# A change to a kernel

A Trainium2 kernel in raw Bass. Each change is traced through the code before it is run; then its result is given, and at the end why.

## The inputs

From the reference program:

~~~python
kernel_name = 'mk_prb_d1_jaxref_r8_68d156'
~~~

The reference program's inputs, by name, type and shape:

~~~text
L0_attn_x: float32 [8, 512, 128]
L0_attn_Wq: float32 [128, 128]
L0_attn_Wv: float32 [128, 128]
L0_attn_Wc: float32 [128, 128]
L0_attn_identity: float32 [128]
L0_attn_W_lh: float32 [128, 128]
L0_attn_W_rh: float32 [128, 128]
L0_ffn_theta: float32 [128, 128]
L0_ffn_phi: float32 [128, 128]
L0_ffn_theta_noise: float32 [128, 128]
L0_ffn_phi_noise: float32 [128, 128]
~~~

## The kernel

This version passes the check below. Parts that the changes do not touch are left out, as marked.

~~~python
from contextlib import ExitStack
import math
import concourse.bass as bass
from concourse import mybir
ALU = mybir.AluOpType
ACT = mybir.ActivationFunctionType
F32 = mybir.dt.float32
BF16 = mybir.dt.bfloat16
I32 = mybir.dt.int32
LN_EPS = 1e-5
RMS_EPS = 1e-6
# ... lines 12 to 19 stand in the diff
TWO_PI_C = 2.0 * math.pi - TWO_PI_A - TWO_PI_B
ROUND = 12582912.0
SIN_MAX = 3.1415925
LN_ITER = 1
def bass_layer(nc, x, Wq, Wv, Wc, identity, W_lh, W_rh, theta, phi, theta_noise, phi_noise, out):
    B, T, C = x.shape
    P = C
    NCHUNK = T // STEPS
    BANK = 512
# ... lines 29 to 60 stand in the diff
            return ctx.enter_context(nc.sbuf_tensor(name, shape, dt))
        def sem(name):
            return ctx.enter_context(nc.semaphore(name))
        bank = [ctx.enter_context(nc.psum_tensor(f"bank{i}", [P, BANK], F32)) for i in range(8)]
        X = sb("X", [P, STEPS, C])
        XN = sb("XN", [P, STEPS, C])
        XF = sb("XF", [P, STEPS, C])
        OUT = sb("OUT", [P, STEPS, C])
        XNT = sb("XNT", [P, STEPS * P])
        VT = sb("VT", [P, STEPS * P])
        UZ = sb("UZ", [P, STEPS // 2 * 3, PITCH])
        W = sb("W", [P, PITCH])
# ... lines 73 to 75 left out
        EDGE = [sb(f"EDGE{i}", [P, B, NCHUNK]) for i in range(2)]
        DIAG = sb("DIAG", [P, P])
        SQE = sb("SQE", [P, PITCH])
# ... lines 79 to 81 left out
        RT = sb("RT", [P, STEPS])
        RINV = sb("RINV", [P, STEPS])
        EINV = sb("EINV", [P, 1])
        EINV2 = sb("EINV2", [P, 1])
        REND = sb("REND", [P, 1])
        RSTART = sb("RSTART", [P, 1])
        SHIFTED = sb("SHIFTED", [P, P])
# ... lines 89 to 92 left out
        SIZE2 = sb("SIZE2", [P, P])
# ... lines 94 to 102 left out
        WQ = sb("WQ", [P, P])
        WV = sb("WV", [P, P])
        WC = sb("WC", [P, P])
        WVT = sb("WVT", [P, P])
        WCT = sb("WCT", [P, P])
        MNT = sb("MNT", [P, 2, P])
        M = sb("M", [P, P])
        O2T = sb("O2T", [P, P])
        OL = sb("OL", [P, P])
        WP = [sb(f"WP{m}", [P, P]) for m in range(2)]
        PX = [sb(f"PX{m}", [P, P]) for m in range(2)]
        PXT = [[sb(f"PXT{m}_{par}", [P, P]) for m in range(2)] for par in range(2)]
# ... lines 115 to 119 left out
        ROOT_OF_ONE = sb("ROOT_OF_ONE", [P, 2])
        H0 = sb("H0", [P, 1])
# ... lines 122 to 127 stand in the diff
        NOISE = sb("NOISE", [P, 2, P])
        TURN = sb("TURN", [P, 2, P])
        CS = sb("CS", [P, 2 * P])
# ... lines 131 to 133 left out
        x_view = x.rearrange("b (k j) c -> (b k) j c", j=STEPS)
        out_view = out.rearrange("b (k j) c -> (b k) j c", j=STEPS)
        names = """wp_loaded w_loaded h0_loaded ang_loaded ones_ready consts_ready ident_ready id15_ready
            polar_ss polar_tot polar_nrm polar_inv polar_nre wp_transposed w_transposed wt_copied
# ... lines 138 to 143 stand in the diff
            shift_placed e0_placed size2_done tol_ready
# ... lines 145 to 147 left out
        S = {n: sem(n) for n in names}
        x_loaded = [sem(f"x_loaded{b}") for b in range(BATCHES)]
        pxt_copied = [sem(f"pxt_copied{m}") for m in range(2)]
        w_ready, ss_ready, r_ready = sem("w_ready"), sem("ss_ready"), sem("r_ready")
        t_done, wt_ready = sem("t_done"), sem("wt_ready")
# ... lines 153 to 155 left out
        einv_ready, diag_ready = sem("einv_ready"), sem("diag_ready")
        rend_ready, shifted, start_ready = sem("rend_ready"), sem("shifted"), sem("start_ready")
        OT = PXT[POLAR_ITERS % 2]
        GRAM, NEXT, NEXTT, PRE = bank[0:2], bank[2:4], bank[4:6], bank[6:8]
# ... lines 160 to 165 stand in the diff
            return buf[:, :, 1:NCHUNK]
        def edge(buf):
            return buf[:, :, :].rearrange("p b k -> p (b k)")
        def ends(ap):
# ... lines 170 to 188 stand in the diff
                sp.wait_ge(S["out_done"], last)
                sp.dma_start(out_view[:, first:last, :], OUT[:, first:last, :]).then_inc(S["stored"], 16)
# ... lines 191 to 193 left out
            with sp.If(more > 0):
                sp.wait_ge(S["redo_out"], (NCHUNK - 1) * STEPS)
# ... lines 196 to 198 left out
        def further_passes(eng, starts, one_step, ended):
            eng.wait_ge(S["flag_ready"], 1)
            more = eng.value_load(FLAG[0:1, 0:1], min_val=0, max_val=1)
            with eng.If(more > 0):
                starts()
                with eng.Fori(1, NCHUNK) as p:
                    one_step(p, 0)
                    with eng.Fori(1, STEPS) as j:
# ... lines 207 to 212 stand in the diff
        def _(pool):
            pool.memset(IDENT[:, :], 0.0).then_inc(S["ident_ready"], 1)
            pool.wait_ge(S["ident_ready"], 1)
            pool.affine_select(out=IDENT[:, :], in_=IDENT[:, :], compare_op=ALU.not_equal, fill=1.0, base=0,
                               pattern=[[-1, P]], channel_multiplier=1).then_inc(S["ident_ready"], 1)
            for src, dst in ((theta, ANG[:, 0, :]), (phi, ANG[:, 1, :]),
# ... lines 219 to 232 stand in the diff
                    pool.wait_ge(S["ffn_root"], f - 1)
                pool.tensor_tensor(FS[:, f % 2, :, :], FSQ[:, f % 2, :, 0:P], FSQ[:, f % 2, :, P:2 * P],
                                   ALU.add).then_inc(S["ffn_sum"], 1)
            def ffn_added(f):
# ... lines 237 to 254 stand in the diff
                    pool.wait_ge(wt_ready, m + 2)
# ... lines 256 to 258 left out
                    wt = WTM[m % 2]
# ... lines 260 to 265 stand in the diff
            further_passes(pool, lambda: None, again, lambda p: None)
        @block.scalar
        def _(act):
            act.dma_start(WP[1][:, :], W_rh).then_inc(S["wp_loaded"], 16)
            act.wait_ge(S["ones_ready"], 1)
# ... lines 271 to 285 stand in the diff
                    act.copy(PXT[it % 2][1][:, :], NEXTT[1][:, 0:P]).then_inc(pxt_copied[1], 1)
                if it < POLAR_ITERS - 1:
                    rows_normalised(it - LN_ITER - 3, 2)
# ... lines 289 to 297 stand in the diff
                if it == POLAR_ITERS - 2:
                    rows_normalised(it - LN_ITER - 2, 2)
                b = it - LN_ITER - 3
                if 0 <= b < BATCHES - 1:
                    xt_copied(b)
                if it == POLAR_ITERS - 2:
                    act.wait_ge(S["turn_d"], 1)
# ... lines 305 to 349 stand in the diff
                    act.wait_ge(S["ffn_sum"], f - 1)
                act.activation(FSQ[:, f % 2, :, :], FB[f % 2][:, :].rearrange("p (a c) -> p a c", a=2),
                               ACT.Square).then_inc(S["ffn_sq"], 1)
            def ffn_root(f):
                act.wait_ge(S["ffn_sum"], f + 1)
# ... lines 355 to 364 stand in the diff
                    act.wait_ge(mid_ready, m + 1)
                    act.activation(SQM[:, 0:E], WMID[:, 0:E], ACT.Square, accum_out=SSM[:, 0:1]).then_inc(ssm_ready, 1)
# ... lines 367 to 381 stand in the diff
                act.wait_ge(S["redo_ss"], redone(p, j) + 1)
                act.activation(RT[:, bass.ds(j, 1)], SSE[:, 0:1], ACT.Sqrt, scale=1.0 / C).then_inc(S["redo_r"], 1)
            further_passes(act, lambda: None, again, lambda p: None)
        @block.vector
        def _(dve):
            dve.memset(ONES[:, :], 1.0).then_inc(S["ones_ready"], 1)
# ... lines 388 to 390 left out
            for b in (YB, PB):
                dve.memset(b[:, P:E], 0.0).then_inc(S["eps_ready"], 1)
            dve.memset(UZ[:, :, P:E], EPS_COL).then_inc(S["eps_ready"], 1)
# ... lines 394 to 437 left out
            def place_h0():
                dve.wait_ge(S["h0_loaded"], 16)
                dve.wait_ge(S["edge_init"], 2)
                for i in range(2):
                    dve.tensor_scalar(EDGE[i][:, :, 0:1], EDGE[i][:, :, 0:1], H0[:, 0:1], None,
                                      ALU.add).then_inc(S["h0_placed"], 1)
            def place_shift():
                dve.memset(SHIFTED[:, :], 0.0).then_inc(S["shift_placed"], 1)
                dve.wait_ge(S["shift_placed"], 1)
                dve.tensor_copy(split(SHIFTED[:, :])[:, :, 1:NCHUNK],
                                ends(IDENT[:, :])).then_inc(S["shift_placed"], 1)
            def place_e0():
                dve.tensor_reduce(E0COL[:, :], split(IDENT[:, :])[:, :, 0], mybir.AxisListType.X,
                                  ALU.add).then_inc(S["e0_placed"], 1)
            def weights_transposed():
# ... lines 453 to 477 stand in the diff
            dve.wait_ge(S["id15_ready"], 1)
            for it in range(POLAR_ITERS):
                for m in range(2):
                    dve.wait_ge(S["gram_done"], it * 2 + m + 1)
                    dve.scalar_tensor_tensor(out=PP[m][:, :], in0=GRAM[m][:, 0:P], scalar=-0.5,
                                             in1=IDENT15[:, :], op0=ALU.mult, op1=ALU.add).then_inc(S["pp_done"], 1)
                    if it and m == 0 or it == POLAR_ITERS - 1:
                        dve.wait_ge(S["px_transposed"], it * 2 - 1 + m)
                        dve.tensor_copy(PXT[it % 2][m][:, :], NEXTT[m][:, 0:P]).then_inc(pxt_copied[m], 1)
                if it == 1:
# ... lines 488 to 497 left out
                row_stats(it - LN_ITER)
                if it == 2:
                    angles_shifted()
                if it == 3:
                    turns()
                if it == POLAR_ITERS - 4:
                    turns_rounded()
                if it == POLAR_ITERS - 3:
                    turns_off(1, TWO_PI_B)
                if it == POLAR_ITERS - 2:
                    turns_off(2, TWO_PI_C)
# ... lines 509 to 527 stand in the diff
                        dve.wait_ge(S["pv_done"], step_of(s) - 3)
# ... lines 529 to 541 stand in the diff
            def mid_norm(m):
                dve.wait_ge(mid_ready, m + 1)
                dve.tensor_tensor_reduce(out=SQM[:, 0:E], in0=WMID[:, 0:E], in1=WMID[:, 0:E], scale=1.0,
# ... lines 545 to 550 stand in the diff
            def end(m, j):
                dve.wait_ge(pre_ready, m + 1)
                dve.wait_ge(rm_ready, m + 1)
                dve.scalar_tensor_tensor(out=W[:, 0:E], in0=UZ[:, uz(j + 1), 0:E], scalar=RT[:, j:j + 1],
                                         in1=PB[:, 0:E], op0=ALU.mult, op1=ALU.add).then_inc(w_ready, 1)
            def mid_transposed(m, j):
                dve.wait_ge(tm_done, j // 2 + 1)
                if j >= 4:
                    dve.wait_ge(S["pv_done"], j - 3)
# ... lines 560 to 566 stand in the diff
                dve.wait_ge(S["rinv_done"], j // 2 + 1)
# ... lines 568 to 585 stand in the diff
                end(m, j)
                if j:
                    written(j - 1)
# ... lines 589 to 595 stand in the diff
                    dve.tensor_scalar(DIAG[:, :], IDENT[:, :], RINV[:, STEPS - 3:STEPS - 2], None,
                                      ALU.mult).then_inc(diag_ready, 1)
# ... lines 598 to 604 stand in the diff
                              ALU.subtract).then_inc(S["diff_done"], 1)
            dve.wait_ge(S["diff_done"], 1)
            dve.tensor_tensor(DIFF2[:, :], DIFF[:, :], DIFF[:, :], ALU.mult).then_inc(S["diff2_done"], 1)
# ... lines 608 to 613 left out
            def end_normalised(n):
                j = STEPS - 1
                dve.tensor_scalar(DIAG[:, :], IDENT[:, :], RINV[:, j:j + 1], None, ALU.mult).then_inc(S["redo_diag"], 1)
# ... lines 617 to 639 left out
        def _(pe):
            def keep_warm(n):
                for _ in range(n):
                    pe.matmul(bank[4][:, 0:P], ONES[:, :], ONES[:, :], start=True, stop=True)
            def fill(n):
                for _ in range(n):
                    pe.matmul(FILL[:, 0:P], ONES16[:, :], ONES16[:, :], start=True, stop=True)
# ... lines 647 to 649 left out
            pe.matmul(PRE[0][:, 0:2], ONES[:, :], SSW[:, :], start=True, stop=True).then_inc(S["polar_tot"], 1)
            pe.wait_ge(S["ident_ready"], 2)
            for m in range(2):
# ... lines 653 to 671 stand in the diff
                    pe.matmul(GRAM[m][:, 0:P], PX[m][:, :], PX[m][:, :], start=True,
                              stop=True).then_inc(S["gram_done"], 1)
                if it:
                    for m in range(2):
                        pe.transpose(NEXTT[m][:, 0:P], PX[m][:, :], IDENT[:, :]).then_inc(S["px_transposed"], 1)
                if it == 1:
                    pe.wait_ge(S["w_loaded"], 3 * 16)
# ... lines 679 to 739 stand in the diff
                if f >= 2:
                    pe.wait_ge(S["ffn_sq"], f - 1)
                for i in range(2):
                    last = pe.matmul(FB[f % 2][:, i * 2 * P:(i + 1) * 2 * P], XNT[:, tile(2 * f + i)], CS[:, :],
# ... lines 744 to 799 stand in the diff
            pe.matmul(YB[0:1, 0:P], MINUS_TOL2[:, :], SIZE2[:, :], start=True, stop=False)
            pe.wait_ge(S["diff2_done"], 1)
            pe.matmul(YB[0:1, 0:P], ONES[:, 0:1], DIFF2[:, :], start=False, stop=True).then_inc(S["same_tot"], 1)
            def end_normalised(n):
                pe.wait_ge(S["redo_diag"], n)
                pe.matmul(TB[:, 0:P], W[:, 0:P], DIAG[:, :], start=True, stop=True).then_inc(S["redo_end"], 1)
# ... lines 806 to 838 left out
~~~

## The check

Each version is built for the chip and then run in the instruction-level simulator with its race detector on. The run must end, and the outputs must be finite and agree with the reference within bounds. A version can fail by a data race, a semaphore race, a deadlock, NaN or inf, wrong values, a read of memory that it has not written, or a refusal by the build. The simulator fills memory that was never written with NaN and refuses most reads of bytes that still belong to an earlier tile.

## Change 1, to the kernel above

~~~diff
--- before.py
+++ after.py
@@ -12,8 +12,8 @@
 NORM_EPS = 1e-8
 POLAR_ITERS = 12
 STEPS = 32
-FIRST = 25
-GUESS_PASSES = 2
+WINDOW = 6
+DECAY = 0.75
 TOL = 2e-5
 TWO_PI_A = 6.28125
 TWO_PI_B = 0.0019350051879882812
@@ -29,32 +29,24 @@
     BT = BANK // P
     BATCHES = STEPS // BT
     STORES = (4, 8, 12, 16, 20, 24, 28, 30, 32)
-    assert P == 128 and B * NCHUNK == P and FIRST % 2 == 1
+    assert P == 128 and B * NCHUNK == P and WINDOW == 6
     E = P + 1
     PITCH = P + 2
     EPS_COL = math.sqrt(RMS_EPS * C)
-    MOVES = [(j, p) for p in range(GUESS_PASSES + 1) for j in range(0 if p else FIRST + 1, STEPS, 2)]
+    ORDER = [BATCHES - 1, BATCHES - 2, *range(BATCHES - 2)]
+    MOVES = [*range(0, STEPS, 2)] * 2
     LAST = len(MOVES)
-    GUESSES = LAST - STEPS // 2
+    GUESSES = LAST // 2
     def step_of(s):
-        return MOVES[s - 1][0] + 1 if s else FIRST
+        return MOVES[s - 1] + 1
     def ends_pass(s):
-        return s > 0 and step_of(s) == STEPS - 1
+        return s % GUESSES == 0
     def bounds_before(s):
         return sum(ends_pass(i) for i in range(s))
     CHECK = bounds_before(LAST)
-    FIRST_PAIR = FIRST // 2
-    PAIRS = [*range(FIRST_PAIR + 1, STEPS // 2), *range(FIRST_PAIR + 1)]
     def uz(j):
         return (j // 2) * 3 + (2 if j % 2 else 0)
-    def pair_width(q):
-        return 2 if q == FIRST_PAIR else 3
-    PAIRS_A = {0: (1, 2, 3), 1: (5, 6), 2: (8, 9)}
-    PAIRS_B = {0: (4,), 1: (7,), 2: (10,), 3: (11,), 4: (12,), 5: (13,), 6: (14,), 7: (15,)}
-    FFN_A = {m: m - 3 for m in range(3, 3 + STEPS // 2)}
-    V_A = {10: 2, 11: 4, 12: 6, 13: 8, 14: 10}
-    V_B = {8: 0, 9: 1, 10: 3, 11: 5, 12: 7, 13: 9, 14: 11, 15: 12, 16: 13, 17: 14, 18: 15}
-    assert GUESSES == 19
+    AHEAD = 2
     ctx = ExitStack()
     with ctx:
         def sb(name, shape, dt=F32):
@@ -122,6 +114,10 @@
         IDENT = sb("IDENT", [P, P])
         IDENT15 = sb("IDENT15", [P, P])
         ONES = sb("ONES", [P, P])
+        WM = sb("WM", [P, 2, P])
+        WN = sb("WN", [P, P])
+        WO2T = sb("WO2T", [P, P])
+        WSUM = sb("WSUM", [P, 2, P])
         ONES16 = sb("ONES16", [P, P], BF16)
         EPS_LN = sb("EPS_LN", [P, 1])
         ANG = sb("ANG", [P, 2, P])
@@ -138,6 +134,7 @@
             gram_done pp_done next_done px_transposed px_copied ol_done ol_copied
             stats_done mv_done sd_done rstd_done shift_done xn_act xn_pool xt_done xt_copied
             mt_done mt_copied m_done m_copied o2_done o2_copied nt_done nt_copied
+            wm_done wm_copied wn_done wn_copied wo2_done wo2_copied wsum_done wsum_copied
             u_first u_first_copied uz_done uz_copied v_done v_copied
             ang_sum turn_a turn_b turn_c turn_d cs_done
             ffn_done ffn_sq ffn_sum ffn_root xf_done h0_placed edge_init eps_ready
@@ -160,6 +157,8 @@
         YB, PB, TB, FILL = bank[0:4]
         FB, PJ = bank[4:6], bank[6:8]
         OUT_BANKS, TM = bank[4:7], bank[7]
+        WB, SB, VB = bank[7], bank[6], bank[3]
+        WSUMS = [WB[:, 0:P], FB[1][:, 0:P], WB[:, 0:P]]
         def split(ap):
             return ap.rearrange("p (b k) -> p b k", b=B)
         def edge_new(buf):
@@ -170,19 +169,19 @@
             return split(ap)[:, :, 0:NCHUNK - 1]
         def tile(j):
             return slice(j * P, (j + 1) * P)
-        def state(s):
-            return W if s else UZ[:, uz(FIRST), :]
         def stationary(s):
             return edge(EDGE[bounds_before(s) % 2]) if ends_pass(s) else WT[s % 2][:, :]
         def norm_of(s):
+            if s == 0:
+                return ONES[:, 0:1]
             return RSTART[:, 0:1] if ends_pass(s) else RT[:, step_of(s):step_of(s) + 1]
         block = ctx.enter_context(nc.Block())
         @block.sync
         def _(sp):
             sp.dma_start(WP[0][:, :], W_lh).then_inc(S["wp_loaded"], 16)
-            for b in range(BATCHES):
+            for i, b in enumerate(ORDER):
                 sp.dma_start(X[:, b * BT:(b + 1) * BT, :], x_view[:, b * BT:(b + 1) * BT, :]).then_inc(x_loaded[b], 16)
-                if b == 1:
+                if i == 1:
                     for src, dst in ((Wv, WV), (Wc, WC), (Wq, WQ)):
                         sp.dma_start(dst[:, :], src).then_inc(S["w_loaded"], 16)
             for first, last in zip((0, *STORES), STORES):
@@ -207,6 +206,8 @@
                         one_step(p, j)
                     ended(p)
             eng.end_ifs()
+        def xt_bank(i):
+            return i % 2 if i < BATCHES - 1 else 0
         def redone(p, j):
             return p * STEPS + (j - STEPS)
         @block.gpsimd
@@ -219,14 +220,11 @@
                              (theta_noise, NOISE[:, 0, :]), (phi_noise, NOISE[:, 1, :])):
                 pool.dma_start(dst, src).then_inc(S["ang_loaded"], 16)
             pool.dma_start(H0[:, :], identity.rearrange("(c a) -> c a", a=1)).then_inc(S["h0_loaded"], 16)
-            for b in range(BATCHES):
-                pool.wait_ge(S["rstd_done"], b + 1)
+            for i, b in enumerate(ORDER):
+                pool.wait_ge(S["rstd_done"], i + 1)
                 for t in (b * BT, b * BT + 3):
                     pool.tensor_scalar(XN[:, t, :], X[:, t, :], MV[:, t, 0:1], RSTD[:, t:t + 1],
                                        ALU.subtract, ALU.mult).then_inc(S["xn_pool"], 1)
-            def end_scaled(e):
-                pool.wait_ge(einv_ready, e + 1)
-                pool.tensor_scalar(DIAG[:, :], IDENT[:, :], EINV[:, 0:1], None, ALU.mult).then_inc(diag_ready, 1)
             def ffn_sum(f):
                 pool.wait_ge(S["ffn_sq"], f + 1)
                 if f >= 2:
@@ -237,18 +235,11 @@
                 pool.wait_ge(S["ffn_root"], f + 1)
                 pool.tensor_tensor(XF[:, 2 * f:2 * f + 2, :], X[:, 2 * f:2 * f + 2, :], FR[:, f % 2, :, :],
                                    ALU.add).then_inc(S["xf_done"], 1)
-            end_scaled(0)
             for f in range(STEPS // 2):
-                if f == FFN_A[GUESSES - 1]:
-                    end_scaled(1)
                 ffn_sum(f)
                 if f:
                     ffn_added(f - 1)
-            ffn_added(STEPS // 2 - 1)
-            pool.wait_ge(wt_ready, GUESSES + 1)
-            pool.tensor_tensor(SIZE2[:, :], edge(EDGE[(CHECK + 1) % 2]), edge(EDGE[(CHECK + 1) % 2]),
-                               ALU.mult).then_inc(S["size2_done"], 1)
-            pool.wait_ge(S["v_copied"], BATCHES)
+            pool.wait_ge(S["v_copied"], 2 * BATCHES)
             for j in range(STEPS):
                 m = GUESSES + j // 2
                 if j % 2:
@@ -260,6 +251,11 @@
                 if j >= 4:
                     pool.wait_ge(S["y_done"], j - 3)
                 pool.tensor_tensor(PV[:, j % 4, :], VT[:, tile(j)], wt[:, :], ALU.mult).then_inc(S["pv_done"], 1)
+                if j == 1:
+                    ffn_added(STEPS // 2 - 1)
+                if j == 3:
+                    pool.tensor_tensor(SIZE2[:, :], edge(EDGE[(CHECK + 1) % 2]), edge(EDGE[(CHECK + 1) % 2]),
+                                       ALU.mult).then_inc(S["size2_done"], 1)
             def again(p, j):
                 pool.wait_ge(S["redo_wt"], redone(p, j) + 1)
                 pool.tensor_tensor(PV[:, 0, :], VT[:, bass.ds(j * P, P)], WT[0][:, :], ALU.mult).then_inc(S["redo_pv"], 1)
@@ -271,15 +267,16 @@
             act.activation(ROOT_OF_ONE[:, 0:1], ONES[:, 0:1], ACT.Sqrt)
             act.wait_ge(S["polar_tot"], 1)
             act.activation(NRM[:, :], PRE[0][:, 0:2], ACT.Sqrt).then_inc(S["polar_nrm"], 1)
-            def rows_normalised(b, k):
-                if 0 <= b < BATCHES:
-                    act.wait_ge(S["shift_done"], b + 1)
-                    t = b * BT + k
+            def rows_normalised(i, k):
+                if 0 <= i < BATCHES:
+                    act.wait_ge(S["shift_done"], i + 1)
+                    t = ORDER[i] * BT + k
                     act.activation(XN[:, t, :], X[:, t, :], ACT.Identity, bias=SHIFT[:, t:t + 1],
                                    scale=RSTD[:, t:t + 1]).then_inc(S["xn_act"], 1)
-            def xt_copied(b):
-                act.wait_ge(S["xt_done"], b + 1)
-                act.copy(XNT[:, b * BANK:(b + 1) * BANK], PRE[b % 2][:, :]).then_inc(S["xt_copied"], 1)
+            def xt_copied(i):
+                b = ORDER[i]
+                act.wait_ge(S["xt_done"], i + 1)
+                act.copy(XNT[:, b * BANK:(b + 1) * BANK], PRE[xt_bank(i)][:, :]).then_inc(S["xt_copied"], 1)
             for it in range(POLAR_ITERS):
                 if 0 < it < POLAR_ITERS - 1:
                     act.wait_ge(S["px_transposed"], it * 2)
@@ -289,9 +286,10 @@
                     for m in range(2):
                         act.wait_ge(S["next_done"], it * 2 + m + 1)
                         act.copy(PX[m][:, :], NEXT[m][:, 0:P]).then_inc(S["px_copied"], 1)
-                b = it - LN_ITER - 1
-                if 0 <= b < BATCHES:
-                    act.wait_ge(S["mv_done"], (b + 1) * BT)
+                i = it - LN_ITER - 1
+                if 0 <= i < BATCHES:
+                    b = ORDER[i]
+                    act.wait_ge(S["mv_done"], (i + 1) * BT)
                     act.activation(SD[:, b * BT:(b + 1) * BT], MV[:, b * BT:(b + 1) * BT, 1:2], ACT.Sqrt,
                                    bias=EPS_LN[:, :]).then_inc(S["sd_done"], 1)
                 rows_normalised(it - LN_ITER - 2, 1)
@@ -305,45 +303,39 @@
                     act.activation(CS[:, :], ANG[:, :, :].rearrange("p a c -> p (a c)"),
                                    ACT.Sin).then_inc(S["cs_done"], 1)
             act.activation(ROOT_OF_ONE[:, 1:2], ONES[:, 0:1], ACT.Sqrt)
+            act.wait_ge(S["wo2_done"], 1)
+            act.activation(WO2T[:, :], NEXT[1][:, 0:P], ACT.Copy, scale=DECAY * DECAY).then_inc(S["wo2_copied"], 1)
             act.wait_ge(S["ol_done"], 1)
             act.copy(OL[:, :], NEXT[0][:, 0:P]).then_inc(S["ol_copied"], 1)
             act.wait_ge(S["m_done"], 1)
             act.copy(M[:, :], GRAM[1][:, 0:P]).then_inc(S["m_copied"], 1)
             act.wait_ge(S["o2_done"], 1)
-            act.copy(O2T[:, :], NEXT[1][:, 0:P]).then_inc(S["o2_copied"], 1)
+            act.copy(O2T[:, :], NEXT[0][:, 0:P]).then_inc(S["o2_copied"], 1)
             xt_copied(BATCHES - 1)
             def root_of_state(s):
-                act.wait_ge(ss_ready, s + 1)
+                act.wait_ge(ss_ready, s)
                 if not ends_pass(s) or s == LAST:
                     j = step_of(s)
                     act.activation(RT[:, j:j + 1], SSE[:, s % 2:s % 2 + 1], ACT.Sqrt,
                                    scale=1.0 / C).then_inc(r_ready, 1)
                     return
-                e = bounds_before(s)
-                act.wait_ge(einv_ready, e + 1)
+                act.wait_ge(einv_ready, 2)
                 act.activation(REND[:, :], SSE[:, s % 2:s % 2 + 1], ACT.Sqrt,
                                scale=EINV2[:, 0:1]).then_inc(rend_ready, 1)
                 act.wait_ge(S["e0_placed"], 1)
-                act.wait_ge(shifted, e + 1)
-                act.activation(RSTART[:, :], FILL[:, P:P + 1], ACT.Identity,
+                act.wait_ge(shifted, 1)
+                act.activation(RSTART[:, :], SB[:, 0:1], ACT.Identity,
                                bias=E0COL[:, 0:1]).then_inc(r_ready, 1)
             def norm_of_state(s):
-                if s == 0:
-                    act.wait_ge(S["u_first_copied"], 1)
-                else:
-                    act.wait_ge(w_ready, s)
-                act.activation(SQE[:, 0:E], state(s)[:, 0:E], ACT.Square,
+                act.wait_ge(w_ready, s)
+                act.activation(SQE[:, 0:E], W[:, 0:E], ACT.Square,
                                accum_out=SSE[:, s % 2:s % 2 + 1]).then_inc(ss_ready, 1)
                 root_of_state(s)
-            def pair_copied(i):
-                q = PAIRS[i]
-                n = pair_width(q)
-                act.wait_ge(S["uz_done"], i + 1)
-                act.copy(UZ[:, uz(2 * q):uz(2 * q) + n, 0:P],
-                         PJ[i % 2][:, 0:n * P].rearrange("p (a c) -> p a c", a=n)).then_inc(S["uz_copied"], 1)
-            def v_copied(b):
-                act.wait_ge(S["v_done"], 2 * b + 2)
-                act.copy(VT[:, b * BANK:(b + 1) * BANK], PJ[b % 2][:, :]).then_inc(S["v_copied"], 1)
+            def pair_copied(q):
+                k = 0 if q else 1
+                act.wait_ge(S["uz_done"], q + 1)
+                act.copy(UZ[:, 3 * q + k:3 * q + 3, 0:P],
+                         PJ[q % 2][:, k * P:3 * P].rearrange("p (a c) -> p a c", c=P)).then_inc(S["uz_copied"], 1)
             def ffn_squared(f):
                 act.wait_ge(S["ffn_done"], f + 1)
                 if f >= 2:
@@ -355,10 +347,10 @@
                 if f >= 2:
                     act.wait_ge(S["xf_done"], f - 1)
                 act.activation(FR[:, f % 2, :, :], FS[:, f % 2, :, :], ACT.Sqrt).then_inc(S["ffn_root"], 1)
-            norm_of_state(0)
-            pair_copied(0)
+            for q in range(AHEAD):
+                pair_copied(q)
             for m in range(LAST):
-                j = MOVES[m][0]
+                j = MOVES[m]
                 if m < GUESSES:
                     act.wait_ge(ssm_ready, m + 1)
                 else:
@@ -367,15 +359,12 @@
                     act.wait_ge(ssm_ready, m + 1)
                 act.activation(RT[:, j:j + 1], SSM[:, 0:1], ACT.Sqrt, scale=1.0 / C).then_inc(rm_ready, 1)
                 norm_of_state(m + 1)
-                for i in (*PAIRS_A.get(m, ()), *PAIRS_B.get(m, ())):
-                    pair_copied(i)
-                if m in FFN_A:
-                    ffn_squared(FFN_A[m])
-                if m - 1 in FFN_A:
-                    ffn_root(FFN_A[m - 1])
-                for i in (V_A.get(m, 0), V_B.get(m, 0)):
-                    if i % 2:
-                        v_copied(i // 2)
+                if m + AHEAD < GUESSES:
+                    pair_copied(m + AHEAD)
+                if m < GUESSES:
+                    ffn_squared(m)
+                if 0 < m <= GUESSES:
+                    ffn_root(m - 1)
             def again(p, j):
                 act.wait_ge(S["redo_w"], redone(p, j) + 1)
                 act.activation(SQE[:, 0:E], W[:, 0:E], ACT.Square, accum_out=SSE[:, 0:1]).then_inc(S["redo_ss"], 1)
@@ -453,25 +442,28 @@
                 dve.wait_ge(S["w_transposed"], 1)
                 dve.tensor_copy(WVT[:, :], PRE[1][:, 2 * P:3 * P]).then_inc(S["wt_copied"], 1)
                 dve.tensor_copy(WCT[:, :], PRE[1][:, 3 * P:4 * P]).then_inc(S["wt_copied"], 1)
-            def row_stats(b):
-                if 0 <= b < BATCHES:
+            def row_stats(i):
+                if 0 <= i < BATCHES:
+                    b = ORDER[i]
                     dve.wait_ge(x_loaded[b], 16)
                     for t in range(b * BT, (b + 1) * BT):
                         dve.bn_stats(STATS[:, t, :], X[:, t, :]).then_inc(S["stats_done"], 1)
-            def row_mean_var(b):
-                if 0 <= b < BATCHES:
-                    for t in range(b * BT, (b + 1) * BT):
-                        dve.wait_ge(S["stats_done"], t + 1)
+            def row_mean_var(i):
+                if 0 <= i < BATCHES:
+                    for k in range(BT):
+                        t = ORDER[i] * BT + k
+                        dve.wait_ge(S["stats_done"], i * BT + k + 1)
                         dve.bn_aggr(MV[:, t, :], STATS[:, t, :]).then_inc(S["mv_done"], 1)
-            def row_rstd(b):
-                if 0 <= b < BATCHES:
-                    dve.wait_ge(S["sd_done"], b + 1)
+            def row_rstd(i):
+                if 0 <= i < BATCHES:
+                    b = ORDER[i]
+                    dve.wait_ge(S["sd_done"], i + 1)
                     dve.reciprocal(RSTD[:, b * BT:(b + 1) * BT],
                                    SD[:, b * BT:(b + 1) * BT]).then_inc(S["rstd_done"], 1)
-            def rows_normalised(b):
-                if 0 <= b < BATCHES:
-                    dve.wait_ge(S["rstd_done"], b + 1)
-                    t = b * BT + 1
+            def rows_normalised(i):
+                if 0 <= i < BATCHES:
+                    dve.wait_ge(S["rstd_done"], i + 1)
+                    t = ORDER[i] * BT + 1
                     dve.scalar_tensor_tensor(out=SHIFT[:, t:t + 2], in0=MV[:, t:t + 2, 0], scalar=-1.0,
                                              in1=RSTD[:, t:t + 2], op0=ALU.mult,
                                              op1=ALU.mult).then_inc(S["shift_done"], 1)
@@ -509,19 +501,31 @@
                     angles_clipped()
                     place_shift()
                     place_e0()
+                    dve.wait_ge(S["wm_done"], 1)
+                    dve.tensor_scalar(WM[:, :, :], WB[:, 0:2 * P].rearrange("p (a c) -> p a c", a=2), DECAY, None,
+                                      ALU.mult).then_inc(S["wm_copied"], 1)
+            dve.wait_ge(S["wn_done"], 1)
+            dve.tensor_scalar(WN[:, :], WB[:, 2 * P:3 * P], DECAY, None, ALU.mult).then_inc(S["wn_copied"], 1)
             for m in (1, 0):
                 dve.wait_ge(S["next_done"], (POLAR_ITERS - 1) * 2 + 2 - m)
                 dve.tensor_copy(OT[m][:, :], NEXTT[m][:, 0:P]).then_inc(pxt_copied[m], 1)
+            def window_sum(i):
+                dve.wait_ge(S["wsum_done"], i + 1)
+                dve.tensor_copy(WSUM[:, i, :], WSUMS[i]).then_inc(S["wsum_copied"], 1)
             dve.wait_ge(S["mt_done"], 1)
             dve.tensor_copy(MNT[:, 0, :], GRAM[0][:, 0:P]).then_inc(S["mt_copied"], 1)
+            window_sum(0)
             dve.wait_ge(S["u_first"], 1)
-            dve.tensor_copy(UZ[:, uz(FIRST), 0:P], FB[0][:, 0:P]).then_inc(S["u_first_copied"], 1)
+            dve.tensor_copy(UZ[:, 0, 0:P], FB[0][:, 0:P]).then_inc(S["u_first_copied"], 1)
+            window_sum(1)
             dve.wait_ge(S["nt_done"], 1)
             dve.tensor_copy(MNT[:, 1, :], GRAM[1][:, 0:P]).then_inc(S["nt_copied"], 1)
+            dve.wait_ge(S["wsum_done"], 3)
+            dve.wait_ge(S["h0_placed"], 2)
+            dve.tensor_copy(edge_new(EDGE[0]), ends(WSUMS[2])).then_inc(wt_ready, 1)
             def transposed(s):
-                dve.wait_ge(t_done, s + 1)
+                dve.wait_ge(t_done, s)
                 if ends_pass(s):
-                    dve.wait_ge(S["h0_placed"], 2)
                     dve.tensor_copy(edge_new(EDGE[bounds_before(s) % 2]), ends(TB[:, 0:P])).then_inc(wt_ready, 1)
                 else:
                     if s >= GUESSES + 3:
@@ -529,13 +533,19 @@
                     dve.tensor_copy(WT[s % 2][:, :], TB[:, 0:P]).then_inc(wt_ready, 1)
             def end_prepared(s):
                 j = step_of(s)
-                dve.wait_ge(r_ready, s + 1)
-                dve.reciprocal(EINV[:, :], RT[:, j:j + 1])
+                dve.wait_ge(r_ready, s)
+                dve.reciprocal(EINV[:, :], RT[:, j:j + 1]).then_inc(einv_ready, 1)
                 dve.reciprocal(EINV2[:, :], SSE[:, s % 2:s % 2 + 1]).then_inc(einv_ready, 1)
+                dve.wait_ge(einv_ready, 1)
+                dve.tensor_scalar(DIAG[:, :], IDENT[:, :], EINV[:, 0:1], None, ALU.mult).then_inc(diag_ready, 1)
             def mid(m, j):
-                dve.wait_ge(S["eps_ready"], 3)
-                dve.wait_ge(S["uz_copied"], min(m, len(PAIRS) - 1) + 1)
-                dve.wait_ge(r_ready, m + 1)
+                if m == 0:
+                    dve.wait_ge(S["eps_ready"], 3)
+                    dve.wait_ge(S["u_first_copied"], 1)
+                elif m < GUESSES:
+                    dve.wait_ge(S["uz_copied"], m + 1)
+                if m:
+                    dve.wait_ge(r_ready, m)
                 dve.wait_ge(y1_done, m + 1)
                 dve.scalar_tensor_tensor(out=WMID[:, 0:E], in0=UZ[:, uz(j), 0:E], scalar=norm_of(m),
                                          in1=YB[:, 0:E], op0=ALU.mult, op1=ALU.add).then_inc(mid_ready, 1)
@@ -545,6 +555,8 @@
                                          scalar=0.0, op0=ALU.mult, op1=ALU.add,
                                          accum_out=SSM[:, 0:1]).then_inc(ssm_ready, 1)
             def second(m, j):
+                if m == 0:
+                    dve.wait_ge(S["uz_copied"], 1)
                 dve.wait_ge(y2_done, m + 1)
                 dve.scalar_tensor_tensor(out=PB[:, 0:P], in0=UZ[:, uz(j) + 1, 0:P], scalar=norm_of(m),
                                          in1=PB[:, 0:P], op0=ALU.mult, op1=ALU.add).then_inc(pre_ready, 1)
@@ -560,7 +572,7 @@
                 dve.tensor_copy(WTM[m % 2][:, :], TM[:, 0:P]).then_inc(wtm_ready, 1)
             def inverses(m, j):
                 dve.wait_ge(rm_ready, m + 1)
-                dve.wait_ge(r_ready, m + 2)
+                dve.wait_ge(r_ready, m + 1)
                 dve.reciprocal(RINV[:, j:j + 2], RT[:, j:j + 2]).then_inc(S["rinv_done"], 1)
             def written(j):
                 dve.wait_ge(S["xf_done"], j // 2 + 1)
@@ -568,18 +580,23 @@
                 dve.wait_ge(S["y_done"], j + 1)
                 dve.scalar_tensor_tensor(out=OUT[:, j, :], in0=OUT_BANKS[j % 3][:, 0:P], scalar=RINV[:, j:j + 1],
                                          in1=XF[:, j, :], op0=ALU.mult, op1=ALU.add).then_inc(S["out_done"], 1)
-            transposed(0)
+            def v_copied(i):
+                dve.wait_ge(S["v_done"], i + 1)
+                dve.tensor_copy(VT[:, i * 2 * P:(i + 1) * 2 * P], VB[:, 0:2 * P]).then_inc(S["v_copied"], 1)
             for m in range(GUESSES):
-                j = MOVES[m][0]
+                j = MOVES[m]
+                if m == GUESSES - 1:
+                    end_prepared(m)
+                if m:
+                    v_copied(m - 1)
                 mid(m, j)
                 mid_norm(m)
                 second(m, j)
-                if ends_pass(m + 1):
-                    end_prepared(m)
                 end(m, j)
                 transposed(m + 1)
+            v_copied(GUESSES - 1)
             for m in range(GUESSES, LAST):
-                j = MOVES[m][0]
+                j = MOVES[m]
                 mid(m, j)
                 second(m, j)
                 mid_transposed(m, j)
@@ -589,7 +606,7 @@
                 if m + 1 < LAST:
                     transposed(m + 1)
                 else:
-                    dve.wait_ge(t_done, LAST + 1)
+                    dve.wait_ge(t_done, LAST)
                     dve.wait_ge(S["pv_done"], STEPS - 4)
                     dve.tensor_copy(WT[LAST % 2][:, :], TB[:, 0:P]).then_inc(wt_ready, 1)
                     dve.wait_ge(S["rinv_done"], STEPS // 2 - 1)
@@ -598,7 +615,7 @@
                 inverses(m, j)
                 written(j)
             written(STEPS - 1)
-            dve.wait_ge(t_done, LAST + 2)
+            dve.wait_ge(t_done, LAST + 1)
             dve.tensor_copy(edge_new(EDGE[CHECK % 2]), ends(TB[:, 0:P])).then_inc(S["edges"], 1)
             dve.wait_ge(S["edges"], 1)
             dve.tensor_tensor(DIFF[:, :], edge(EDGE[CHECK % 2]), edge(EDGE[(CHECK + 1) % 2]),
@@ -653,19 +670,39 @@
                 last = pe.transpose(PRE[1][:, m * P:(m + 1) * P], WP[m][:, :], IDENT[:, :])
             last.then_inc(S["wp_transposed"], 1)
             keep_warm(2)
-            def transpose_tiles(b):
-                if not 0 <= b < BATCHES:
+            def transpose_tiles(i):
+                if not 0 <= i < BATCHES:
                     return
-                if b < 2:
+                if i < 2:
                     pe.wait_ge(S["polar_nrm"], 1)
                     pe.wait_ge(S["wt_copied"], 2)
                 else:
-                    pe.wait_ge(S["xt_copied"], b - 1)
+                    pe.wait_ge(S["xt_copied"], max(k for k in range(i) if xt_bank(k) == xt_bank(i)) + 1)
                 for k in range(BT):
-                    pe.wait_ge(*((S["xn_pool"], 2 * b + 1), (S["xn_act"], 2 * b + 1),
-                                 (S["xn_act"], 2 * b + 2), (S["xn_pool"], 2 * b + 2))[k])
-                    last = pe.transpose(PRE[b % 2][:, k * P:(k + 1) * P], XN[:, b * BT + k, :], IDENT[:, :])
+                    pe.wait_ge(*((S["xn_pool"], 2 * i + 1), (S["xn_act"], 2 * i + 1),
+                                 (S["xn_act"], 2 * i + 2), (S["xn_pool"], 2 * i + 2))[k])
+                    last = pe.transpose(PRE[xt_bank(i)][:, k * P:(k + 1) * P], XN[:, ORDER[i] * BT + k, :], IDENT[:, :])
                 last.then_inc(S["xt_done"], 1)
+            def window_matrices():
+                xt = PXT[(POLAR_ITERS - 2) % 2]
+                pe.wait_ge(S["xt_copied"], BATCHES - 2)
+                pe.matmul(WB[:, 0:P], WQ[:, :], xt[1][:, :], start=True, stop=True)
+                pe.matmul(WB[:, P:2 * P], xt[1][:, :], WQ[:, :], start=True, stop=True).then_inc(S["wm_done"], 1)
+            def window_step():
+                pe.wait_ge(S["wm_copied"], 1)
+                pe.matmul(WB[:, 2 * P:3 * P], WM[:, 1, :], PXT[(POLAR_ITERS - 2) % 2][0][:, :], start=True,
+                          stop=True).then_inc(S["wn_done"], 1)
+            def window_pair(i):
+                if i == 0:
+                    pe.wait_ge(S["wn_copied"], 1)
+                j = STEPS - WINDOW + 2 * i
+                pe.matmul(WSUMS[i], WN[:, :], XNT[:, tile(j)], start=True, stop=False)
+                return pe.matmul(WSUMS[i], WM[:, 0, :], XNT[:, tile(j + 1)], start=False, stop=i == 0)
+            def window_taken_on(i):
+                if i == 0:
+                    pe.wait_ge(S["wo2_copied"], 1)
+                pe.wait_ge(S["wsum_copied"], i + 1)
+                pe.matmul(WSUMS[i + 1], WO2T[:, :], WSUM[:, i, :], start=False, stop=True).then_inc(S["wsum_done"], 1)
             for it in range(POLAR_ITERS):
                 for m in range(2):
                     pe.wait_ge(S["px_copied"], it * 2 + m + 1)
@@ -679,61 +716,69 @@
                     for i, w in enumerate((WV, WC)):
                         last = pe.transpose(PRE[1][:, (2 + i) * P:(3 + i) * P], w[:, :], IDENT[:, :])
                     last.then_inc(S["w_transposed"], 1)
+                if it == POLAR_ITERS - 1:
+                    window_step()
                 if it < POLAR_ITERS - 1:
                     for m in range(2):
                         pe.wait_ge(pxt_copied[m], it + 1)
                         pe.wait_ge(S["pp_done"], it * 2 + m + 1)
                         pe.matmul(NEXT[m][:, 0:P], PXT[it % 2][m][:, :], PP[m][:, :], start=True,
                                   stop=True).then_inc(S["next_done"], 1)
+                    if it == POLAR_ITERS - 2:
+                        window_matrices()
                     transpose_tiles(it - LN_ITER - 3)
             for m in (1, 0):
                 pe.wait_ge(pxt_copied[m], POLAR_ITERS)
                 pe.wait_ge(S["pp_done"], (POLAR_ITERS - 1) * 2 + m + 1)
                 pe.matmul(NEXTT[m][:, 0:P], PP[m][:, :], PXT[(POLAR_ITERS - 1) % 2][m][:, :], start=True,
                           stop=True).then_inc(S["next_done"], 1)
+            pe.matmul(NEXT[1][:, 0:P], PX[0][:, :], PXT[(POLAR_ITERS - 1) % 2][0][:, :], start=True,
+                      stop=True).then_inc(S["wo2_done"], 1)
             pe.matmul(NEXT[0][:, 0:P], PXT[(POLAR_ITERS - 1) % 2][0][:, :], PP[0][:, :], start=True,
                       stop=True).then_inc(S["ol_done"], 1)
             pe.wait_ge(pxt_copied[1], POLAR_ITERS + 1)
             pe.matmul(GRAM[0][:, 0:P], WQ[:, :], OT[1][:, :], start=True, stop=True).then_inc(S["mt_done"], 1)
+            window_pair(0).then_inc(S["wsum_done"], 1)
+            window_pair(1)
             pe.matmul(GRAM[1][:, 0:P], OT[1][:, :], WQ[:, :], start=True, stop=True).then_inc(S["m_done"], 1)
+            pe.wait_ge(S["mt_copied"], 1)
+            pe.matmul(FB[0][:, 0:P], XNT[:, tile(0)], MNT[:, 0, :], start=True, stop=True).then_inc(S["u_first"], 1)
+            window_taken_on(0)
+            window_pair(2)
             pe.wait_ge(pxt_copied[0], POLAR_ITERS + 1)
             pe.wait_ge(S["ol_copied"], 1)
-            pe.matmul(NEXT[1][:, 0:P], OL[:, :], OT[0][:, :], start=True, stop=True).then_inc(S["o2_done"], 1)
-            pe.wait_ge(S["mt_copied"], 1)
-            pe.wait_ge(S["xt_copied"], FIRST // BT + 1)
-            pe.matmul(FB[0][:, 0:P], XNT[:, tile(FIRST)], MNT[:, 0, :], start=True, stop=True).then_inc(S["u_first"], 1)
-            for b in range(POLAR_ITERS - LN_ITER - 4, BATCHES):
-                transpose_tiles(b)
+            pe.matmul(NEXT[0][:, 0:P], OL[:, :], OT[0][:, :], start=True, stop=True).then_inc(S["o2_done"], 1)
             pe.wait_ge(S["m_copied"], 1)
             pe.matmul(GRAM[1][:, 0:P], M[:, :], OT[0][:, :], start=True, stop=True).then_inc(S["nt_done"], 1)
+            for i in range(POLAR_ITERS - LN_ITER - 4, BATCHES):
+                transpose_tiles(i)
+            window_taken_on(1)
             def transposed(s):
-                if s == 0:
-                    pe.wait_ge(S["u_first_copied"], 1)
-                    pe.wait_ge(S["o2_copied"], 1)
-                else:
-                    pe.wait_ge(w_ready, s)
-                if ends_pass(s) and s < LAST:
-                    e = bounds_before(s)
-                    pe.wait_ge(diag_ready, e + 1)
+                pe.wait_ge(w_ready, s)
+                if s == GUESSES:
+                    pe.wait_ge(diag_ready, 1)
                     pe.matmul(TB[:, 0:P], W[:, 0:P], DIAG[:, :], start=True, stop=True).then_inc(t_done, 1)
                     pe.wait_ge(S["shift_placed"], 2)
-                    pe.wait_ge(rend_ready, e + 1)
-                    pe.matmul(FILL[:, P:P + 1], SHIFTED[:, :], REND[:, :], start=True, stop=True).then_inc(shifted, 1)
+                    pe.wait_ge(S["uz_copied"], GUESSES)
+                    pe.wait_ge(rend_ready, 1)
+                    pe.matmul(SB[:, 0:1], SHIFTED[:, :], REND[:, :], start=True, stop=True).then_inc(shifted, 1)
                 else:
-                    pe.transpose(TB[:, 0:P], state(s)[:, 0:P], IDENT[:, :]).then_inc(t_done, 1)
-            def pair(i):
-                q = PAIRS[i]
-                if i < 2:
-                    pe.wait_ge(S["xt_copied"], BATCHES - 1 + i)
+                    pe.transpose(TB[:, 0:P], W[:, 0:P], IDENT[:, :]).then_inc(t_done, 1)
+            def pair(q):
+                if q == 0:
+                    pe.wait_ge(S["nt_copied"], 1)
+                    pe.matmul(PJ[0][:, P:2 * P], XNT[:, tile(0)], MNT[:, 1, :], start=True, stop=True)
                 else:
-                    pe.wait_ge(S["uz_copied"], i - 1)
-                pe.wait_ge(S["nt_copied"], 1)
-                b = PJ[i % 2]
-                last = pe.matmul(b[:, 0:2 * P], XNT[:, tile(2 * q)], MNT[:, :, :].rearrange("p a c -> p (a c)"),
-                                 start=True, stop=True)
-                if q != FIRST_PAIR:
-                    last = pe.matmul(b[:, 2 * P:3 * P], XNT[:, tile(2 * q + 1)], MNT[:, 0, :], start=True, stop=True)
-                last.then_inc(S["uz_done"], 1)
+                    if q == AHEAD:
+                        pe.wait_ge(S["xt_copied"], BATCHES)
+                    if q >= 2:
+                        pe.wait_ge(S["uz_copied"], q - 1)
+                    else:
+                        pe.wait_ge(wt_ready, 1)
+                    pe.matmul(PJ[q % 2][:, 0:2 * P], XNT[:, tile(2 * q)], MNT[:, :, :].rearrange("p a c -> p (a c)"),
+                              start=True, stop=True)
+                pe.matmul(PJ[q % 2][:, 2 * P:3 * P], XNT[:, tile(2 * q + 1)], MNT[:, 0, :], start=True,
+                          stop=True).then_inc(S["uz_done"], 1)
             def ffn(f):
                 if f == 0:
                     pe.wait_ge(S["cs_done"], 1)
@@ -744,56 +789,50 @@
                                      start=True, stop=True)
                 last.then_inc(S["ffn_done"], 1)
             def values(i):
-                b, half = divmod(i, 2)
-                if i == 0:
-                    pe.wait_ge(S["uz_copied"], len(PAIRS))
-                if half == 0 and b >= 2:
-                    pe.wait_ge(S["v_copied"], b - 1)
-                pe.matmul(PJ[b % 2][:, half * 2 * P:(half + 1) * 2 * P], WVT[:, :],
-                          XNT[:, b * BANK + half * 2 * P:b * BANK + (half + 1) * 2 * P],
-                          start=True, stop=True).then_inc(S["v_done"], 1)
+                if i:
+                    pe.wait_ge(S["v_copied"], i)
+                pe.matmul(VB[:, 0:2 * P], WVT[:, :], XNT[:, i * 2 * P:(i + 1) * 2 * P], start=True,
+                          stop=True).then_inc(S["v_done"], 1)
             def projected(j):
                 if j == 0:
                     pe.wait_ge(S["ffn_sq"], STEPS // 2)
-                    pe.wait_ge(S["v_copied"], BATCHES)
                 if j >= 3:
                     pe.wait_ge(S["out_done"], j - 2)
                 pe.wait_ge(S["pv_done"], j + 1)
                 pe.matmul(OUT_BANKS[j % 3][:, 0:P], PV[:, j % 4, :], WCT[:, :], start=True,
                           stop=True).then_inc(S["y_done"], 1)
-            transposed(0)
             pair(0)
             for m in range(LAST):
-                j = MOVES[m][0]
+                j = MOVES[m]
                 pe.wait_ge(wt_ready, m + 1)
                 pe.matmul(YB[:, 0:P], stationary(m), OT[0][:, :], start=True, stop=True).then_inc(y1_done, 1)
+                if m == 0:
+                    pe.wait_ge(S["o2_copied"], 1)
                 pe.matmul(PB[:, 0:P], stationary(m), O2T[:, :], start=True, stop=True).then_inc(y2_done, 1)
-                for i in PAIRS_A.get(m, ()):
-                    pair(i)
-                if m in FFN_A:
-                    ffn(FFN_A[m])
-                if m in V_A:
-                    values(V_A[m])
+                if m == 0:
+                    pair(1)
+                if m + AHEAD < GUESSES:
+                    pair(m + AHEAD)
+                if m < GUESSES:
+                    ffn(m)
                 if m >= GUESSES:
                     if j:
                         projected(j - 1)
-                        fill(3)
+                        fill(2)
                     else:
-                        pe.wait_ge(S["v_copied"], BATCHES)
+                        pe.wait_ge(S["v_copied"], 2 * BATCHES)
                     pe.wait_ge(mid_ready, m + 1)
                     pe.transpose(TM[:, 0:P], WMID[:, 0:P], IDENT[:, :]).then_inc(tm_done, 1)
-                    fill(3)
+                    fill(6)
                 transposed(m + 1)
-                for i in PAIRS_B.get(m, ()):
-                    pair(i)
-                if m in V_B:
-                    values(V_B[m])
-                if m >= GUESSES:
+                if m < GUESSES:
+                    values(m)
+                else:
                     projected(j)
-                    fill(4)
+                    fill(2)
             projected(STEPS - 1)
             pe.wait_ge(wt_ready, LAST + 1)
-            pe.wait_ge(diag_ready, CHECK + 1)
+            pe.wait_ge(diag_ready, 2)
             pe.matmul(TB[:, 0:P], W[:, 0:P], DIAG[:, :], start=True, stop=True).then_inc(t_done, 1)
             pe.wait_ge(S["size2_done"], 1)
             pe.wait_ge(S["tol_ready"], 1)
~~~

### Trace

1. Hunks in order.
- Constants: FIRST and GUESS_PASSES go; WINDOW=6 and DECAY=0.75 come in.
- Tables: ORDER=[7,6,0..5]; MOVES=[0,2..30]*2, so LAST=32, GUESSES=16; AHEAD=2.
- Buffers WM, WN, WO2T, WSUM; semaphores wm/wn/wo2/wsum done and copied.
- Banks: WB=bank7, SB=bank6, VB=bank3; WSUMS=[bank7, bank5, bank7], columns 0:P.
- Loads and row statistics go by ORDER position; xt_bank(7)=0, else i%2.
- Pool: DIAG moves to the vector engine; SIZE2 and the last ffn_added move into the PV loop.
- Scalar: wo2 copy, O2T from NEXT[0], state-0 norm removed, one pair per move.
- Vector: window copies, EDGE[0] start, end_prepared, v_copied.
- Tensor: window matmuls, pair, values, projected, fill counts.

2. Tables. step_of(s)=MOVES[s-1]+1; step_of(16)=31, step_of(32)=31. ends_pass(s) is s%16==0, true at 0, 16, 32. bounds_before(0)=0, (16)=1, (32)=2, so CHECK=2. stationary(0)=EDGE[0], stationary(16)=EDGE[1]; the final edge goes to EDGE[0] and is compared with EDGE[1]. SIZE2 reads EDGE[(2+1)%2]=EDGE[1]. norm_of(0)=ONES column, norm_of(16)=RSTART. These agree.

3. Banks: GRAM=0,1; NEXT=2,3; NEXTT=4,5; PRE=6,7. WB is bank 7, which is also PRE[1]. Does window_matrices write bank 7 while tiles are still there? It runs at it=10, before transpose_tiles(6). Tiles run at it=4..10 as i=0..6. It waits `xt_copied` >= 6, so positions 0..5 are copied, including 5, the last PRE[1] use. Position 6 uses bank 6, and 7 uses xt_bank 0, also bank 6. Bank 7 is free.

4. Does scalar supply that count? At iteration it it copies position it-4; at it=9 that is 5, the sixth. At it=10 it copies position 6, after tensor's transpose_tiles(6) in it=10. Scalar's it=10 items before that are px copies and norms whose producers precede. The wait of 6 is met at scalar's it=9. No cycle.

5. `xt = PXT[(POLAR_ITERS - 2) % 2]` is PXT[0]. At it=10 the same loop waits `pxt_copied[m]` >= 11, written at it=10. At it=11 the copies go to PXT[1]; OT=PXT[0] is overwritten by vector's OT copies after next_done 23 and 24, issued after window_step. window_step reads PXT[0][0] at it=11. The OT copy waits `next_done` 22+2-m, later on the in-order tensor queue; matmuls complete in program order by the Trainium skill's TensorE page. window_matrices reads PXT[0][1] earlier still. These close.

6. WM: matrix 0 is WQ^T·xt1, matrix 1 is xt1^T·WQ. Vector waits wm_done in the block holding angles_clipped, place_shift, place_e0 (iteration number left out; an earlier deadlock question). wm_done comes at tensor it=10. If that block is at it=11, the `next` work it needs precedes. If at it=10, vector must already have given pp_done 21,22 and pxt_copied[0]; those lines come at the top of its body, before the block. Later row_stats are far past. row_rstd in it=10 or so: tensor's wm_done needs only xt_copied 6 and next matmuls. transpose_tiles(6) needs rstd, after wm_done in the queue. No cycle either way, provided the block is at it>=10; the shown sequence POLAR_ITERS-4, -3, -2 puts it at -1 or so, which is compatible.

7. At it=11, tensor: gram m=0,1, transposes px, then window_step waits wm_copied. Vector at it=11 needs gram_done 23, then px_transposed 21 for `it*2-1+m`, then 22: all before window_step. Vector reads GRAM and NEXTT, then wm. No cycle. WB columns 256:384 are written by window_step while vector reads columns 0:256? It waits wm_copied first. Vector reads columns 256:384 after wn_done. The next bank-7 write is window_pair(0), which waits wn_copied. No collision.

8. NEXT[1]=bank 3: wo2 matmul writes after the final NEXTT matmuls. Last reader of bank 3 is scalar px_copied at it=10; tensor waited px_copied 24 at it=11. Operands: PX[0] is a state at it=11, with PXT[1][0] its transpose: PX^T·PX^T=(PX·PX)^T. pxt_copied[0]>=12 was waited. Scalar copies bank 3 to WO2T with scale 0.5625. PX[0] is not rewritten at it=11 (the copy is under `it < POLAR_ITERS-1`, as the next_done counts suggest). Legal: SBUF output, PSUM input.

9. NEXT[0]=bank 2: ol then o2. o2 waits ol_copied, and scalar reads it for O2T after o2_done. Scalar's order is wo2, ol, m, o2, xt7. Tensor's order is wo2, ol, mt, pair0, pair1, m, u_first, taken_on(0), pair(2), o2, nt, tiles(7), taken_on(1). Does scalar m copy before taken_on? Scalar m needs m_done only. Tensor's window_pair(0) waits wn_copied; vector gives that right after the loop. Fine.

10. WSUMS[1]=FB[1]=bank 5=NEXTT[1]. window_pair(1) writes bank 5 with vector's OT[1] copy from NEXTT[1] preceding: tensor waited `pxt_copied[1]` >= 13. Closed. FB[0]=bank 4=NEXTT[0]: u_first writes bank 4 after waiting mt_copied; vector's OT[0] copy precedes mt_copied on the vector queue, and mt_copied fires on completion of a later vector op. Vector in-order completion: the queue is strict FIFO by the PSUM page, so does the race detector see NEXTT[0]'s read ordered? Later instruction finishing after the earlier one is an assumption on the same engine; the old code had the wait `pxt_copied[0]` 13 before o2 and so before u_first. Now `pxt_copied[0]` >= 13 comes after u_first. Vector order is OT[1], OT[0], mt copy. The mt copy waits mt_done but does not itself wait pxt_copied[0].

11. The question is whether that ordering counts. The tensor engine's wait on mt_copied implies the mt copy completed on vector; the OT[0] copy was issued before it. The skill states "ScalarE/VectorE/GpSimdE queues are strict FIFO", with read-after-write being the exposed hazard. A read of bank 4 by an earlier instruction is over before a later one's completion. The passing code similarly uses such edges, e.g. one einv semaphore after two reciprocals. This is left open as a small risk.

12. Interleaved groups. WSUMS[0] in bank 7: pair(0) start/stop alone, then window_sum(0) copies. WSUMS[1] in bank 5: pair(1) starts, stays open across m, u_first (bank 4), then taken_on(0) adds WO2T^T·WSUM0. No start in bank 5 between. WSUMS[2] in bank 7: pair(2) starts after wsum_copied 1 was waited; it stays open across o2 (bank 2), nt (bank 1), tiles(7) (bank 6). taken_on(1) adds. No clearing in bank 7. Closed.

13. window_pair reads tiles 26..31: j=26,27 | 28,29 | 30,31. Batches 6 and 7, positions 1 and 0, copied at xt_copied 2. Tensor waited 6. Values: the sum is a guess for the ending state, only a start value; its error is washed by the two passes, or caught by the check and the further passes.

14. Vector order: mt copy, window_sum(0), u_first copy, window_sum(1), nt copy, wsum 3, EDGE[0]. Tensor: mt, pair0, m, u_first needs mt_copied, taken_on(0) needs wsum_copied 1 and wo2_copied, nt needs m_copied, tiles(7), taken_on(1) needs wsum_copied 2. Tiles(7) waits xt_copied 7 (largest k with bank 0 is 6), given by scalar in its it=10, and its xn counts 15, 16. All precede. No cycle. GRAM[0] is bank 0, reused as YB; y1 waits wt_ready 1, after mt copy. GRAM[1] holds m then nt; nt waits m_copied. nt goes to bank 1=PB.

15. PB columns P:E and YB columns P:E are set to zero by the vector at the kernel start per `dve.memset(b[:, P:E], 0.0)`, eps_ready. TB is bank 2, FILL bank 3. y2 writes PB columns 0:P after pair(0) waits nt_copied. Closed. O2T: y2 waits o2_copied at m=0. OUT_BANKS=4,5,6 and TM=7.

16. PJ=banks 6,7. pair(0) writes bank 6 columns P:3P; bank 6 was last read by scalar xt_copied(7). pair(0) waits nt_copied only, from vector. Tensor itself waited wsum_copied 2, wo2_copied and the like. Is xt_copied(7) ordered before pair(0)? tiles(7) fills all 512 columns of bank 6, scalar copies it, and the copy raises xt_copied to 8.

17. Tensor next runs taken_on(1), which waits wsum_copied 2 from vector, and pair(0) waits nt_copied, from vector. nt_done fires before tiles(7). Neither comes after scalar's xt_copied(7). The wait `xt_copied` >= BATCHES stands only under `if q == AHEAD`, that is q=2. Thus pair(0)'s `pe.matmul(PJ[0][:, P:2 * P], XNT[:, tile(0)], ...)` writes bank 6 while scalar reads PRE[0][:, :] of bank 6. The old pair waited `xt_copied` BATCHES-1+i, 7 then 8, with old bank b%2: position 7 lay in bank 7, position 6 in bank 6.

18. Check for hidden orders: is scalar's copy delayed or bounded by something tensor waits? Scalar does o2 copy, then xt_copied(7) after xt_done 8. tiles(7) ends, then taken_on(1) is one matmul if wsum_copied 2 is up, then pair(0). Vector's window_sum(1) waits wsum_done 2, from taken_on(0), well before tiles(7); nt copy likewise is done or nearly so. Vector and scalar do not wait on each other here: vector's wsum 3 wait follows. So pair(0) issues about one matmul after tiles(7), while the copy of 512 columns runs or has not begun. No edge orders them. Columns P:3P overlap the copy's columns, so even the bytes conflict, and the PSUM page calls a TensorE write against a ScalarE read on one bank and quadrant a collision.

19. Remaining places. pair(1) writes bank 7 after wt_ready 1, given after the vector read of WSUMS[2]: fine. ffn(0) writes bank 4 after u_first: read by vector before wt_ready. ffn(1) bank 5 read likewise. SB column 0 of bank 6 waits uz_copied 16, and pair(14) is its last writer. VB bank 3: values(0) follows WO2T's copy, waited at wo2_copied. values(i) waits v_copied i. Fill writes bank 3 from move 16 after v_copied 16. Vector v_copied(m-1) waits v_done m, issued by tensor after transposed(m): no cycle. The 12-or-so new rows of SBUF are 7 × 512 B, about 3.5 KiB; the total cannot be formed.

20. r_ready: norm s gives one each, so waits m and m+1 match. einv_ready reaches 2; DIAG reads EINV after a wait of 1. diag_ready 2 comes from the later vector DIAG. These agree.

21. Weighing: step 17 is met early and on the ordinary schedule, since nothing in the tensor queue waits for the eighth tile copy before pair(0). Step 11 is a lesser doubt. A deadlock was not found. The forecast is a data race on bank 6 between pair(0)'s matmul and scalar's copy of the last tile batch.

Verdict before the run: it fails with a data race (chance of passing: 8 in 100).

### Result

The version failed with a data race.

~~~text
PsumBankConflict: PSUM bank conflict (core 0): Activation READ(bank6) and the earlier PE WRITE(bank6) both use PSUM bank 6, partitions 0-31, and nothing orders them: the earlier instruction is PE instruction #135 and engine Activation is only synchronized with PE instructions through #132.
Prior Instruction I-2207 :  PE Matmult out=[dt.float32@bank6_set+256:[[512, 128], [1, 128]]] in=[dt.float32@MNT_set:[[256, 128], [1, 128]], dt.float32@XNT_set+128:[[4096, 128], [1, 128]]] start_tensor_calc=True stop_tensor_calc=True tile_size=(128, 128) tile_position=(0, 0)  update:S[uz_done]++1
Current Instruction I-501 : ACT TensorCopy wait:S[xt_done]>=8 out=[dt.float32@XNT_set+2560:[[4096, 128], [1, 512]]] in=[dt.float32@bank6_set:[[512, 128], [1, 512]]]  update:S[xt_copied]++1
~~~

## Why change 1 failed

Another version passed the same check. Against the failing version:

~~~diff
--- before.py
+++ after.py
@@ -158,6 +158,7 @@
         FB, PJ = bank[4:6], bank[6:8]
         OUT_BANKS, TM = bank[4:7], bank[7]
         WB, SB, VB = bank[7], bank[6], bank[3]
+        PAIR_BANKS = [VB, *[PJ[q % 2] for q in range(1, GUESSES)]]
         WSUMS = [WB[:, 0:P], FB[1][:, 0:P], WB[:, 0:P]]
         def split(ap):
             return ap.rearrange("p (b k) -> p b k", b=B)
@@ -335,7 +336,7 @@
                 k = 0 if q else 1
                 act.wait_ge(S["uz_done"], q + 1)
                 act.copy(UZ[:, 3 * q + k:3 * q + 3, 0:P],
-                         PJ[q % 2][:, k * P:3 * P].rearrange("p (a c) -> p a c", c=P)).then_inc(S["uz_copied"], 1)
+                         PAIR_BANKS[q][:, k * P:3 * P].rearrange("p (a c) -> p a c", c=P)).then_inc(S["uz_copied"], 1)
             def ffn_squared(f):
                 act.wait_ge(S["ffn_done"], f + 1)
                 if f >= 2:
@@ -767,17 +768,16 @@
             def pair(q):
                 if q == 0:
                     pe.wait_ge(S["nt_copied"], 1)
-                    pe.matmul(PJ[0][:, P:2 * P], XNT[:, tile(0)], MNT[:, 1, :], start=True, stop=True)
+                    pe.wait_ge(S["wo2_copied"], 1)
+                    pe.matmul(VB[:, P:2 * P], XNT[:, tile(0)], MNT[:, 1, :], start=True, stop=True)
                 else:
                     if q == AHEAD:
                         pe.wait_ge(S["xt_copied"], BATCHES)
-                    if q >= 2:
+                    if q >= 3:
                         pe.wait_ge(S["uz_copied"], q - 1)
-                    else:
-                        pe.wait_ge(wt_ready, 1)
-                    pe.matmul(PJ[q % 2][:, 0:2 * P], XNT[:, tile(2 * q)], MNT[:, :, :].rearrange("p a c -> p (a c)"),
+                    pe.matmul(PAIR_BANKS[q][:, 0:2 * P], XNT[:, tile(2 * q)], MNT[:, :, :].rearrange("p a c -> p (a c)"),
                               start=True, stop=True)
-                pe.matmul(PJ[q % 2][:, 2 * P:3 * P], XNT[:, tile(2 * q + 1)], MNT[:, 0, :], start=True,
+                pe.matmul(PAIR_BANKS[q][:, 2 * P:3 * P], XNT[:, tile(2 * q + 1)], MNT[:, 0, :], start=True,
                           stop=True).then_inc(S["uz_done"], 1)
             def ffn(f):
                 if f == 0:
@@ -791,6 +791,8 @@
             def values(i):
                 if i:
                     pe.wait_ge(S["v_copied"], i)
+                else:
+                    pe.wait_ge(S["uz_copied"], 1)
                 pe.matmul(VB[:, 0:2 * P], WVT[:, :], XNT[:, i * 2 * P:(i + 1) * 2 * P], start=True,
                           stop=True).then_inc(S["v_done"], 1)
             def projected(j):
~~~

`xt_bank(7)` returns 0, so the last tile batch is transposed into `PRE[0]`, which is bank 6, and scalar reads the whole bank with `act.copy(XNT[...], PRE[xt_bank(i)][:, :])` after `xt_done` reaches 8. `PJ[0]` is the same bank 6. `pair(0)` waits only `nt_copied`, which vector gives from `nt_done`, a matmul issued before `transpose_tiles(7)`. The only wait on `xt_copied` at `BATCHES` stands under `if q == AHEAD`, two pairs later. So the matmul of tile 1 with `MNT[:, 0, :]`, columns 256 to 383 of bank 6 (I-2207), is ordered neither before nor after scalar's 512-column read (I-501). The message says this: scalar is synchronized with the tensor engine only through #132, the write is #135.

The repair moves pair 0 to bank 3 through `PAIR_BANKS`, on both the writing and the reading side, and waits `wo2_copied` first, since scalar's WO2T copy was bank 3's last reader. `values(0)` then waits `uz_copied` 1. Pair 2, the next bank-6 writer, already waits `xt_copied` 8. This cures the fault.

On a chip it can do harm: the PSUM page has a TensorE write against a ScalarE read on one bank and quadrant raise `PSUM_COLLISION`, and the bytes overlap too (not run).

The trace in hindsight. The forecast was right. Steps 16 to 18 decided it: `pair(0)` waits only `nt_copied`, while `xt_copied` 8 is first awaited at q=2.

Step 17's account of the old code holds too: before the change the last batch used b%2=1, bank 7, and `PAIRS` index 0 waited 7 for bank 6 and index 1 waited 8 for bank 7, so the waits matched.

Step 6 is false in calling the iteration number left out and in placing the block "at -1 or so": by the line numbers `angles_clipped()`, line 509, follows `turns_off(2, TWO_PI_C)` under `if it == POLAR_ITERS - 2:`, so vector waits `wm_done` at it=10, and what step 6 says for it=10 applies. Step 7's "then wm" fails with it: vector copies WM in it=10, before its it=11 reads of GRAM and NEXTT. Step 8's condition is printed, as `if it < POLAR_ITERS - 1:`. Step 19 miscounts the new buffers: WM, WN, WO2T and WSUM take 2+1+1+2 = 6 rows of 512 B, 3 KiB per partition, not 7 rows. None of these slips touches the verdict. Step 11's doubt about `u_first` is eased: the passing version leaves those lines alone and passes.

To carry over. When a change moves a last transfer to another PSUM bank or reorders the work that follows, check that the next writer of that bank is ordered after the transfer's reader, as by a wait on its semaphore, not just on one given earlier.
